# A change to a kernel

A Trainium2 kernel in raw Bass. Each change is traced through the code before it is run; then its result is given, and at the end why.

## The inputs

The reference program's inputs, by name, type and shape:

~~~text
r_x: int32 [4096, 40]
L0_rec_lin_table: float32 [100000, 1]
L0_rec_V_table: float32 [100000, 64]
L0_rec_W1: float32 [64, 64]
L0_rec_b1: float32 [64]
L0_rec_W2: float32 [64, 1]
L0_rec_b2: float32 [1]
L0_rec_Wf: float32 [64, 1]
L0_rec_bf: float32 [1]
~~~

## The kernel

This version passes the check below.

~~~python
from contextlib import ExitStack
import concourse.bass as bass
from concourse import mybir
ALU = mybir.AluOpType
ACT = mybir.ActivationFunctionType
F32 = mybir.dt.float32
F32R = mybir.dt.float32r
I32 = mybir.dt.int32
AX_X = mybir.AxisListType.X
P = 128
BANK = 512
HALVES = 2
def attentional_fm(nc, x_idx, lin_first, lin_last, W1, b1, W2, b2, Wf, bf, out):
    G, _, FH = x_idx.shape
    F = FH // HALVES
    K = W1.shape[0]
    ROW = K + 1
    ND = F // 2 + 1
    NSK = F // 2 - 1
    FPC = BANK // P
    NQ = ND * F // FPC
    CPT = 5
    NT = NQ // CPT
    FPT = CPT * FPC
    TRING = 3
    HRING = 10
    STEP = 4
    NS = -(-NQ // STEP)
    SLOTS = 32 // HALVES
    NB = -(-NS // SLOTS)
    QPAD = NS * STEP
    NET = F // FPC
    FX = F + F // 2
    NTAIL = 18
    SKEW = NSK * 2 * F
    LRING = 2
    SOFTMAX_AT = {9: (0, 1, 2), 13: (3, 4, 5), 16: (6, 7, 8), 19: (9, 10, 11), 22: (12,), 23: (13, 14, 15, 16, 17)}
    whole = {0, 5, 9, 13, 16, 19, 22, NT - 1}
    assert 2 * K == P and NQ % CPT == 0 and NT % TRING == 0 and NT % LRING == 0 and NQ % HRING == 0
    assert F % FPT == 0 and FPT * 2 == F and NQ % 3 == 0
    assert lin_first.shape[1] == lin_last.shape[1] == ROW
    with ExitStack() as ctx:
        def sb(name, shape, dt=F32):
            return ctx.enter_context(nc.sbuf_tensor(name, shape, dt))
        def sem(name):
            return ctx.enter_context(nc.semaphore(name))
        w1_diag = sb("w1_diag", [P, P])
        w1_hi = sb("w1_hi", [P, P], F32R)
        w1_lo = sb("w1_lo", [P, P], F32R)
        w2_slot = sb("w2_slot", [P, SLOTS * 32])
        wf_slot = sb("wf_slot", [P, SLOTS * 32])
        w2_col = sb("w2_col", [P, 1])
        wf_col = sb("wf_col", [P, 1])
        b1_col = sb("b1_col", [P, 1])
        b2_col = sb("b2_col", [P, 1])
        bf_col = sb("bf_col", [P, 1])
        ident = sb("ident", [P, P])
        idx = sb("idx", [P, FH], I32)
        gate = sb("gate", [P, 2])
        raw = sb("raw", [P, F, HALVES * ROW])
        et = sb("et", [P, 2, F * P])
        prod = sb("prod", [P, TRING, FPT * P])
        prod_hi = sb("prod_hi", [P, TRING, FPT * P], F32R)
        prod_lo = sb("prod_lo", [P, LRING, FPT * P], F32R)
        hid = sb("hid", [P, HRING, BANK])
        stage = sb("stage", [P, 2, BANK])
        pair = sb("pair", [P, 2, HALVES, QPAD * FPC])
        back = sb("back", [P, HALVES, SKEW + F])
        mx = sb("mx", [P, 2, HALVES, F])
        mrow = sb("mrow", [P, HALVES, FX])
        zn = sb("zn", [P, 3, 2 * HALVES, F])
        rz = sb("rz", [P, HALVES, F])
        share = sb("share", [P, HALVES, F])
        inter = sb("inter", [P, G * HALVES])
        linear = sb("linear", [P, G * HALVES])
        logit = sb("logit", [P, 2, G * HALVES])
        prob = sb("prob", [P, G * HALVES])
        y_rows = sb("y_rows", [G * HALVES, P])
        ps = ctx.enter_context(nc.psum_tensor("ps", [P, 8, BANK], F32))
        Z, S, D, T = (0, 1, 2), (3, 4), (5, 6), 7
        w_zero = sem("w_zero")
        w_loaded = sem("w_loaded")
        w_ready = sem("w_ready")
        w1_rounded = sem("w1_rounded")
        id_ready = sem("id_ready")
        gate_done = sem("gate_done")
        idx_loaded = sem("idx_loaded")
        first_rows = [sem(f"first_rows{i}") for i in range(NET)]
        gathered = sem("gathered")
        lin_done = sem("lin_done")
        et_done = sem("et_done")
        et_copied = sem("et_copied")
        prod_ready = sem("prod_ready")
        hi_ready = sem("hi_ready")
        lo_ready = sem("lo_ready")
        prod_used = sem("prod_used")
        z_done = sem("z_done")
        hid_ready = sem("hid_ready")
        block_done = sem("block_done")
        block_staged = sem("block_staged")
        sg_done = sem("sg_done")
        sg_copied = sem("sg_copied")
        tail = sem("tail")
        row_max = sem("row_max")
        slot_zero = sem("slot_zero")
        exp_done = sem("exp_done")
        logit_ready = sem("logit_ready")
        prob_ready = sem("prob_ready")
        y_turned = sem("y_turned")
        y_ready = sem("y_ready")
        stored = sem("stored")
        block = ctx.enter_context(nc.Block())
        def wait(eng, s, value):
            if not isinstance(value, int) or value > 0:
                eng.wait_ge(s, value)
        def over_groups(eng, body):
            body(0, True, False)
            with eng.Fori(1, G - 1) as g:
                body(g, False, False)
            body(G - 1, False, True)
        def parity(g):
            return g % 2 if isinstance(g, int) else g & 1
        def skewable(t):
            return t[:, :, 0:SKEW].rearrange("p h (d x) -> p h d x", x=2 * F)
        def skewed(t):
            return t[:, :, F - 1:F - 1 + NSK * (2 * F - 1)].rearrange("p h (d x) -> p h x d", x=2 * F - 1)[:, :, 0:F, :]
        STAGE_AT = {18: 0, 33: 1, 48: 2}
        STAGE_LAST_AT = 2
        TURN_AT = {31: (0, 0), 32: (0, 1), 42: (1, 0), 43: (1, 1), 51: (2, 0), 52: (2, 1)}
        TURN_LAST_AT = {4: 0, 7: 1}
        ET_AT = {k: i for i, k in enumerate((22, 23, 25, 26, 27, 28, 36, 37, 38, 41))}
        LIN_AT = 28
        LOAD_AT = 0
        EXP_AT = {17: 1, 21: 0}
        assert NB == 4 and len(ET_AT) == NET
        for at, n in STAGE_AT.items():
            assert SLOTS * (n + 1) <= at < SLOTS * (n + 2) - 1
            assert all(k < at for k, (m, _) in TURN_AT.items() if m < n) and all(k > at for k, (m, _) in TURN_AT.items() if m == n)
        def split_before(g, j):
            return g * (NT - len(whole)) + len([t for t in range(j) if t not in whole])
        def rows_there(eng, n):
            if isinstance(n, int) and n == 0:
                for s in first_rows:
                    eng.wait_ge(s, 16 * FPC * HALVES)
            else:
                eng.wait_ge(gathered, n * (16 * FH))
        @block.sync
        def _(sp):
            sp.wait_ge(w_zero, 1)
            for h in range(HALVES):
                half = slice(K * h, K * (h + 1))
                sp.dma_start(w1_diag[half, half], W1).then_inc(w_loaded, 16)
                sp.dma_start(w2_col[half, :], W2).then_inc(w_loaded, 16)
                sp.dma_start(wf_col[half, :], Wf).then_inc(w_loaded, 16)
                sp.dma_start(b1_col[half, :], b1.rearrange("(a o) -> a o", o=1)).then_inc(w_loaded, 16)
            sp.dma_start(b2_col[:], b2.rearrange("(a o) -> a o", o=1).to_broadcast([P, 1])).then_inc(w_loaded, 16)
            sp.dma_start(bf_col[:], bf.rearrange("(a o) -> a o", o=1).to_broadcast([P, 1])).then_inc(w_loaded, 16)
            sp.dma_start(idx[:], x_idx[0]).then_inc(idx_loaded, 16)
            sp.wait_ge(y_ready, 1)
            sp.dma_start(out.rearrange("(c p) -> c p", p=P), y_rows[:]).then_inc(stored, 16)
            sp.wait_ge(stored, 16)
        @block.gpsimd
        def _(pool):
            nc.gpsimd.memset(gate[:], 0.0).then_inc(gate_done, 1)
            pool.wait_ge(gate_done, 1)
            nc.gpsimd.memset(w1_diag[:], 0.0).then_inc(w_zero, 1)
            def gather(g, first=False):
                pool.wait_ge(idx_loaded, g * 16 + 16)
                pool.wait_ge(gate_done, g + 1)
                nc.gpsimd.tensor_tensor(gate[:, 1:2], gate[:, 0:1], gate[:, 0:1], ALU.add).then_inc(gate_done, 1)
                for r in range(FH):
                    nc.gpsimd.indirect_dma_start(
                        out=raw[:, r // HALVES, ROW * (r % HALVES):ROW * (r % HALVES + 1)], out_offset=None,
                        in_=(lin_first, lin_last)[r % HALVES],
                        in_offset=bass.IndirectOffsetOnAxis(ap=idx[:, r:r + 1], axis=0)).then_inc(
                            first_rows[r // (FPC * HALVES)] if first else gathered, 16)
            nc.gpsimd.memset(ident[:], 0.0).then_inc(w_zero, 1)
            pool.wait_ge(w_zero, 2)
            nc.gpsimd.affine_select(out=ident[:], in_=ident[:], compare_op=ALU.not_equal, fill=1.0, base=0,
                                    pattern=[[-1, P]], channel_multiplier=1).then_inc(id_ready, 1)
            gather(0, first=True)
            with pool.Fori(1, G) as g:
                gather(g)
        @block.tensor
        def _(pe):
            def turn_embeddings(n, i):
                if isinstance(n, int) and n == 0:
                    pe.wait_ge(first_rows[i], 16 * FPC * HALVES)
                else:
                    if i == 0:
                        pe.wait_ge(gathered, n * (16 * FH))
                    before = len([k for k in TURN_AT if k < min(k for k in ET_AT if ET_AT[k] == i)])
                    wait(pe, sg_copied, (n - 1) * (4 * NB) + 2 * before)
                wait(pe, et_copied, n * NET + i)
                for j in range(FPC):
                    f = FPC * i + j
                    mm = nc.tensor.transpose(ps[:, T, P * j:P * (j + 1)], raw[:, f, 1:1 + HALVES * K], ident[:])
                mm.then_inc(et_done, 1)
            def hidden(g, k):
                for q in range(STEP * k, min(STEP * k + STEP, NQ)):
                    j, at = q // CPT, slice(BANK * (q % CPT), BANK * (q % CPT + 1))
                    if q % CPT == 0 and j not in whole:
                        pe.wait_ge(lo_ready, split_before(g, j) + 1)
                    if q >= 3:
                        pe.wait_ge(hid_ready, g * NQ + (q - 2))
                    z = ps[:, Z[q % 3], :]
                    if j in whole:
                        mm = nc.tensor.matmul(z, w1_diag[:], prod[:, j % TRING, at], start=True, stop=True)
                    else:
                        hi, lo = prod_hi[:, j % TRING, at], prod_lo[:, j % LRING, at]
                        nc.tensor.matmul(z, w1_hi[:], hi, start=True, stop=False)
                        nc.tensor.matmul(z, w1_hi[:], lo, start=False, stop=False)
                        mm = nc.tensor.matmul(z, w1_lo[:], hi, start=False, stop=True)
                    mm.then_inc(z_done, 1)
            def dots(g, k):
                n, t = k // SLOTS, k % SLOTS
                if t == 0:
                    wait(pe, block_staged, g * (2 * NB) + 2 * (n - 1))
                for c, q in enumerate(range(STEP * k, min(STEP * k + STEP, NQ))):
                    if q % CPT == 0:
                        pe.wait_ge(prod_ready, g * NT + (q // CPT + 1))
                    mm = nc.tensor.matmul(ps[32 * c:32 * c + 32, D[n % 2], :], wf_slot[:, 32 * t:32 * t + 32],
                                          prod[:, (q // CPT) % TRING, BANK * (q % CPT):BANK * (q % CPT + 1)],
                                          start=(t == 0), stop=(t == slots_of(n, c) - 1))
                    if q % CPT == CPT - 1:
                        mm.then_inc(prod_used, 1)
            def scores(g, k):
                n, t = k // SLOTS, k % SLOTS
                qs = range(STEP * k, min(STEP * k + STEP, NQ))
                pe.wait_ge(hid_ready, g * NQ + (qs[-1] + 1))
                for c, q in enumerate(qs):
                    mm = nc.tensor.matmul(ps[32 * c:32 * c + 32, S[n % 2], :], w2_slot[:, 32 * t:32 * t + 32],
                                          hid[:, q % HRING, :], start=(t == 0), stop=(t == slots_of(n, c) - 1))
                if t == SLOTS - 1 or k == NS - 1:
                    mm.then_inc(block_done, 1)
            def slots_of(n, c):
                return len([k for k in range(SLOTS * n, min(SLOTS * n + SLOTS, NS)) if STEP * k + c < NQ])
            def turn_block(g, n, which, after_et):
                pe.wait_ge(block_staged, g * (2 * NB) + (2 * n + which + 1))
                wait(pe, sg_copied, g * (4 * NB) + (4 * n + 2 * which))
                pe.wait_ge(et_copied, after_et)
                for j in range(FPC):
                    mm = nc.tensor.transpose(ps[:, T, P * j:P * (j + 1)], stage[:, which, P * j:P * (j + 1)], ident[:])
                mm.then_inc(sg_done, 1)
            def body(g, first, last):
                dots(g, 0)
                for k in range(NS):
                    hidden(g, k)
                    if k + 1 < NS - 1:
                        dots(g, k + 1)
                    if k > 0:
                        scores(g, k - 1)
                    if not first and k in TURN_LAST_AT:
                        turn_block(g - 1, NB - 1, TURN_LAST_AT[k], g * NET + NET)
                    if k in TURN_AT:
                        n, which = TURN_AT[k]
                        later = 0 if last else len([e for e in ET_AT if e < k])
                        turn_block(g, n, which, g * NET + (NET + later))
                    if not last and k in ET_AT:
                        turn_embeddings(g + 1, ET_AT[k])
                dots(g, NS - 1)
                scores(g, NS - 1)
            pe.wait_ge(id_ready, 1)
            for i in range(NET):
                turn_embeddings(0, i)
            pe.wait_ge(w_loaded, 16 * (4 * HALVES + 2))
            pe.wait_ge(w_ready, 2 * HALVES + 1)
            over_groups(pe, body)
            for which in range(2):
                turn_block(G - 1, NB - 1, which, G * NET)
            pe.wait_ge(prob_ready, 1)
            nc.tensor.transpose(ps[0:G * HALVES, T, 0:P], prob[:], ident[:]).then_inc(y_turned, 1)
        @block.scalar
        def _(act):
            def copy_embeddings(n, i):
                act.wait_ge(et_done, n * NET + (i + 1))
                home = et[:, bass.ds(parity(n), 1), :].rearrange("p a x -> p (a x)")
                nc.scalar.copy(home[:, BANK * i:BANK * (i + 1)], ps[:, T, :]).then_inc(et_copied, 1)
            def round_tile(g, j):
                act.wait_ge(prod_ready, g * NT + (j + 1))
                wait(act, z_done, g * NQ + CPT * (j - TRING + 1))
                nc.scalar.copy(prod_hi[:, j % TRING, :], prod[:, j % TRING, :]).then_inc(hi_ready, 1)
            def stage_block(g, n):
                act.wait_ge(block_done, g * NB + (n + 1))
                wait(act, sg_done, g * (2 * NB) + 2 * n)
                nc.scalar.copy(stage[:, 0, :], ps[:, S[n % 2], :]).then_inc(block_staged, 1)
                nc.scalar.copy(stage[:, 1, :], ps[:, D[n % 2], :]).then_inc(block_staged, 1)
            def unpack_block(g, n, which):
                slots = min(SLOTS, NS - SLOTS * n)
                act.wait_ge(sg_done, g * (2 * NB) + (2 * n + which + 1))
                if n == 0 and which == 0:
                    wait(act, tail, g * NTAIL)
                src = ps[:, T, :].rearrange("p (i c h t) -> p i c h t", i=FPC, c=STEP, h=HALVES)
                for h in range(HALVES):
                    a = SLOTS * STEP * FPC * n
                    to = pair[:, which, h, a:a + slots * STEP * FPC].rearrange("p (t c i) -> p i c t", c=STEP, i=FPC)
                    if which == 0:
                        nc.scalar.activation(to, src[:, :, :, h, 0:slots], ACT.Identity,
                                             bias=b2_col[:, 0:1]).then_inc(sg_copied, 1)
                    else:
                        nc.scalar.copy(to, src[:, :, :, h, 0:slots]).then_inc(sg_copied, 1)
            def exponentials(g, which):
                if which == 1:
                    act.wait_ge(tail, g * NTAIL + 6)
                    v = skewable(back)[:, :, :, 0:F]
                else:
                    act.wait_ge(tail, g * NTAIL + 7)
                    v = pair[:, 0, :, 0:ND * F]
                nc.scalar.activation(v, v, ACT.Exp).then_inc(exp_done, 1)
            def load_indices(n):
                act.wait_ge(lin_done, n * 1)
                nc.scalar.dma_start(idx[:], x_idx[bass.ds(n, 1)].rearrange("a p f -> (a p) f")).then_inc(idx_loaded, 16)
            def body(g, first, last):
                for k in range(NS):
                    if not last and k == LOAD_AT:
                        load_indices(g + 1)
                    if k == 0:
                        round_tile(g, 1)
                    for q in range(STEP * k, min(STEP * k + STEP, NQ)):
                        act.wait_ge(z_done, g * NQ + (q + 1))
                        nc.scalar.activation(hid[:, q % HRING, :], ps[:, Z[q % 3], :], ACT.Relu,
                                             bias=b1_col[:, 0:1]).then_inc(hid_ready, 1)
                    for j in range(2, NT):
                        if j not in whole and (CPT * (j - 2) + 2) // STEP == k:
                            round_tile(g, j)
                    if k in STAGE_AT:
                        stage_block(g, STAGE_AT[k])
                    if k in TURN_AT:
                        unpack_block(g, *TURN_AT[k])
                    if not first:
                        if k == STAGE_LAST_AT:
                            stage_block(g - 1, NB - 1)
                        if k in TURN_LAST_AT:
                            unpack_block(g - 1, NB - 1, TURN_LAST_AT[k])
                        if k in EXP_AT:
                            exponentials(g - 1, EXP_AT[k])
                    if not last and k in ET_AT:
                        copy_embeddings(g + 1, ET_AT[k])
            act.wait_ge(w_loaded, 16 * (4 * HALVES + 2))
            nc.scalar.copy(w1_hi[:], w1_diag[:]).then_inc(w1_rounded, 1)
            for i in range(NET):
                copy_embeddings(0, i)
            over_groups(act, body)
            stage_block(G - 1, NB - 1)
            for which in range(2):
                unpack_block(G - 1, NB - 1, which)
            exponentials(G - 1, 1)
            exponentials(G - 1, 0)
            act.wait_ge(logit_ready, 1)
            nc.scalar.activation(prob[:], logit[:, 1, :], ACT.Sigmoid, bias=bf_col[:, 0:1]).then_inc(prob_ready, 1)
        @block.vector
        def _(dve):
            def product(g, j):
                d, i0 = (j * FPT) // F, (j * FPT) % F
                if j == 0:
                    dve.wait_ge(et_copied, g * NET + NET)
                wait(dve, prod_used, g * NT + (j - TRING + 1))
                if (j - TRING) % NT in whole:
                    wait(dve, z_done, g * NQ + CPT * (j - TRING + 1))
                home = et[:, bass.ds(parity(g), 1), :].rearrange("p a x -> p (a x)")
                straight = min(FPT, F - i0 - d)
                for a, b, to in ((0, straight, i0 + d), (straight, FPT, 0)):
                    if a < b:
                        ins = nc.vector.tensor_tensor(prod[:, j % TRING, P * a:P * b], home[:, P * (i0 + a):P * (i0 + b)],
                                                      home[:, P * to:P * (to + b - a)], ALU.mult)
                ins.then_inc(prod_ready, 1)
            def rest_of_tile(g, j):
                dve.wait_ge(hi_ready, split_before(g, j) + 1)
                wait(dve, z_done, g * NQ + CPT * (j - LRING + 1))
                dve.wait_ge(prod_ready, g * NT + (j + 1))
                nc.vector.tensor_tensor(prod_lo[:, j % LRING, :], prod[:, j % TRING, :],
                                        prod_hi[:, j % TRING, :].bitcast(F32), ALU.subtract).then_inc(lo_ready, 1)
            def linear_part(n):
                rows_there(dve, n)
                nc.vector.tensor_reduce(linear[:, bass.ds(n * HALVES, HALVES)],
                                        raw[:, :, 0:HALVES * ROW:HALVES * ROW - 1].rearrange("p f h -> p h f"), AX_X,
                                        ALU.add).then_inc(lin_done, 1)
            def diagonals(which, a, b):
                return pair[:, which, :, F * a:F * b].rearrange("p h (d i) -> p h d i", i=F)
            def softmax_step(g, s):
                def after(step):
                    dve.wait_ge(tail, g * NTAIL + (step + 1))
                once, again = skewable(back)[:, :, :, 0:F], skewable(back)[:, :, :, F:2 * F]
                if s == 0:
                    dve.wait_ge(sg_copied, g * (NB * 4) + NB * 4)
                    ins = nc.vector.tensor_copy(once, diagonals(0, 1, NSK + 1))
                elif s == 1:
                    ins = nc.vector.tensor_copy(again, diagonals(0, 1, NSK + 1))
                elif s == 2:
                    ins = nc.vector.tensor_reduce(mx[:, 0], diagonals(0, 0, ND).rearrange("p h d i -> p h i d"), AX_X,
                                                  ALU.max)
                elif s == 3:
                    after(1)
                    ins = nc.vector.tensor_reduce(mx[:, 1], skewed(back), AX_X, ALU.max)
                elif s == 4:
                    after(3)
                    nc.vector.tensor_tensor(mrow[:, :, 0:F], mx[:, 0], mx[:, 1], ALU.max).then_inc(row_max, 1)
                    dve.wait_ge(row_max, g + 1)
                    ins = nc.vector.tensor_copy(mrow[:, :, F:FX], mrow[:, :, 0:FX - F])
                elif s == 5:
                    after(4)
                    row_of = bass.AP(tensor=mrow[:].tensor, offset=1, ap=[[HALVES * FX, P], [FX, HALVES], [1, NSK], [1, F]])
                    ins = nc.vector.tensor_tensor(once, diagonals(0, 1, NSK + 1), row_of, ALU.subtract)
                elif s == 6:
                    after(5)
                    ins = nc.vector.tensor_tensor(diagonals(0, 0, ND), diagonals(0, 0, ND),
                                                  mrow[:, :, 0:F].unsqueeze(2).to_broadcast([P, HALVES, ND, F]),
                                                  ALU.subtract)
                elif s == 7:
                    dve.wait_ge(exp_done, g * 2 + 1)
                    ins = nc.vector.tensor_copy(again, once)
                elif s == 8:
                    after(7)
                    ins = nc.vector.tensor_reduce(zn[:, 1, 0:HALVES], skewed(back), AX_X, ALU.add)
                elif s == 9:
                    after(8)
                    ins = nc.vector.tensor_tensor(once, once, diagonals(1, 1, NSK + 1), ALU.mult)
                elif s == 10:
                    after(9)
                    ins = nc.vector.tensor_copy(again, once)
                elif s == 11:
                    after(10)
                    ins = nc.vector.tensor_reduce(zn[:, 1, HALVES:2 * HALVES], skewed(back), AX_X, ALU.add)
                elif s == 12:
                    dve.wait_ge(exp_done, g * 2 + 2)
                    ins = nc.vector.tensor_tensor(pair[:, 1, :, 0:ND * F], pair[:, 0, :, 0:ND * F],
                                                  pair[:, 1, :, 0:ND * F], ALU.mult)
                elif s == 13:
                    after(12)
                    v = pair[:, :, :, 0:ND * F].rearrange("p w h x -> p (w h) x").rearrange("p w (d i) -> p w i d", i=F)
                    ins = nc.vector.tensor_reduce(zn[:, 0], v, AX_X, ALU.add)
                elif s == 14:
                    after(13)
                    ins = nc.vector.tensor_tensor(zn[:, 2], zn[:, 0], zn[:, 1], ALU.add)
                elif s == 15:
                    after(14)
                    ins = nc.vector.reciprocal(rz[:], zn[:, 2, 0:HALVES])
                elif s == 16:
                    after(15)
                    ins = nc.vector.tensor_tensor(share[:], zn[:, 2, HALVES:2 * HALVES], rz[:], ALU.mult)
                elif s == 17:
                    after(16)
                    ins = nc.vector.tensor_reduce(inter[:, bass.ds(g * HALVES, HALVES)], share[:], AX_X, ALU.add)
                ins.then_inc(tail, 1)
            def body(g, first, last):
                for j in range(NT):
                    product(g, j)
                    if j > 0 and j - 1 not in whole:
                        rest_of_tile(g, j - 1)
                    if not first:
                        for s in SOFTMAX_AT.get(j, ()):
                            softmax_step(g - 1, s)
                    if not last and j == LIN_AT:
                        linear_part(g + 1)
            dve.wait_ge(w1_rounded, 1)
            nc.vector.tensor_tensor(w1_lo[:], w1_diag[:], w1_hi[:].bitcast(F32), ALU.subtract).then_inc(w_ready, 1)
            nc.vector.memset(w2_slot[:], 0.0).then_inc(slot_zero, 1)
            nc.vector.memset(wf_slot[:], 0.0).then_inc(slot_zero, 1)
            dve.wait_ge(slot_zero, 2)
            dve.wait_ge(w_loaded, 16 * (4 * HALVES + 2))
            for slot, col in ((w2_slot, w2_col), (wf_slot, wf_col)):
                for h in range(HALVES):
                    half = slice(K * h, K * (h + 1))
                    to = bass.AP(tensor=slot[:].tensor, offset=K * h * SLOTS * 32 + SLOTS * h,
                                 ap=[[SLOTS * 32, K], [33, SLOTS]])
                    nc.vector.tensor_copy(to, col[half, 0:1].to_broadcast([K, SLOTS])).then_inc(w_ready, 1)
            linear_part(0)
            over_groups(dve, body)
            for s in range(NTAIL):
                softmax_step(G - 1, s)
            dve.wait_ge(tail, G * NTAIL)
            dve.wait_ge(lin_done, G)
            nc.vector.tensor_tensor(logit[:, 1, :], inter[:], linear[:], ALU.add).then_inc(logit_ready, 1)
            dve.wait_ge(y_turned, 1)
            nc.vector.tensor_copy(y_rows[:], ps[0:G * HALVES, T, 0:P]).then_inc(y_ready, 1)
def kernel(**inputs):
    import numpy as np
    import concourse.bacc as bacc
    from concourse.bass_utils import run_bass_kernel_spmd
    x = np.asarray(inputs["r_x"])
    batch, fields = x.shape
    groups = batch // (HALVES * P)
    x = x.reshape(groups, HALVES, P, fields).transpose(0, 2, 3, 1).reshape(groups, P, fields * HALVES)
    V, lin = inputs["L0_rec_V_table"], inputs["L0_rec_lin_table"]
    arrays = {"x_idx": x, "lin_first": np.concatenate([lin, V], axis=1), "lin_last": np.concatenate([V, lin], axis=1)}
    for name in ("W1", "b1", "W2", "b2", "Wf", "bf"):
        arrays[name] = inputs["L0_rec_" + name]
    arrays = {n: np.ascontiguousarray(a) for n, a in arrays.items()}
    nc = bacc.Bacc("TRN2", target_bir_lowering=False, num_devices=1)
    args = [nc.dram_tensor(n, a.shape, mybir.dt.from_np(a.dtype), kind="ExternalInput").ap() for n, a in arrays.items()]
    args.append(nc.dram_tensor("y", (batch,), F32, kind="ExternalOutput").ap())
    attentional_fm(nc, *args)
    r = run_bass_kernel_spmd(nc, [arrays], core_ids=[0])
    return r.results[0]["y"]
~~~

## The check

Each version is built for the chip and then run in the instruction-level simulator with its race detector on. The run must end, and the outputs must be finite and agree with the reference within bounds. A version can fail by a data race, a semaphore race, a deadlock, NaN or inf, wrong values, a read of memory that it has not written, or a refusal by the build. The simulator fills memory that was never written with NaN and refuses most reads of bytes that still belong to an earlier tile.

## Change 1, to the kernel above

~~~diff
--- before.py
+++ after.py
@@ -22,6 +22,7 @@
     CPT = 5
     NT = NQ // CPT
     FPT = CPT * FPC
+    SIDES = F // FPT
     TRING = 3
     HRING = 10
     STEP = 4
@@ -36,8 +37,11 @@
     LRING = 2
     SOFTMAX_AT = {9: (0, 1, 2), 13: (3, 4, 5), 16: (6, 7, 8), 19: (9, 10, 11), 22: (12,), 23: (13, 14, 15, 16, 17)}
     whole = {0, 5, 9, 13, 16, 19, 22, NT - 1}
+    own = set()
+    ROUND_CUT = 3
+    ROUND_AT = (2, 4)
     assert 2 * K == P and NQ % CPT == 0 and NT % TRING == 0 and NT % LRING == 0 and NQ % HRING == 0
-    assert F % FPT == 0 and FPT * 2 == F and NQ % 3 == 0
+    assert SIDES == 2 and SIDES * FPT == F and NT == SIDES * ND and NQ % 3 == 0
     assert lin_first.shape[1] == lin_last.shape[1] == ROW
     with ExitStack() as ctx:
         def sb(name, shape, dt=F32):
@@ -92,6 +96,7 @@
         et_copied = sem("et_copied")
         prod_ready = sem("prod_ready")
         hi_ready = sem("hi_ready")
+        own_hi = sem("own_hi")
         lo_ready = sem("lo_ready")
         prod_used = sem("prod_used")
         z_done = sem("z_done")
@@ -128,16 +133,22 @@
         STAGE_LAST_AT = 2
         TURN_AT = {31: (0, 0), 32: (0, 1), 42: (1, 0), 43: (1, 1), 51: (2, 0), 52: (2, 1)}
         TURN_LAST_AT = {4: 0, 7: 1}
+        FIRST_ET_AT = {2: 6, 4: 7, 6: 8, 8: 9}
         ET_AT = {k: i for i, k in enumerate((22, 23, 25, 26, 27, 28, 36, 37, 38, 41))}
         LIN_AT = 28
-        LOAD_AT = 0
+        FIRST_LIN_AT = 7
+        LOAD_AT, FIRST_LOAD_AT = 0, 9
         EXP_AT = {17: 1, 21: 0}
-        assert NB == 4 and len(ET_AT) == NET
+        assert NB == 4 and len(ET_AT) == NET and FIRST_LIN_AT < LIN_AT
         for at, n in STAGE_AT.items():
             assert SLOTS * (n + 1) <= at < SLOTS * (n + 2) - 1
             assert all(k < at for k, (m, _) in TURN_AT.items() if m < n) and all(k > at for k, (m, _) in TURN_AT.items() if m == n)
         def split_before(g, j):
             return g * (NT - len(whole)) + len([t for t in range(j) if t not in whole])
+        def own_before(g, j):
+            return g * len(own) + len([t for t in own if t < j])
+        def pieces_before(g, j):
+            return g * (2 * (NT - len(whole) - len(own))) + 2 * len([t for t in range(j) if t not in whole and t not in own])
         def rows_there(eng, n):
             if isinstance(n, int) and n == 0:
                 for s in first_rows:
@@ -250,6 +261,8 @@
                         dots(g, k + 1)
                     if k > 0:
                         scores(g, k - 1)
+                    if first and k in FIRST_ET_AT:
+                        turn_embeddings(0, FIRST_ET_AT[k])
                     if not first and k in TURN_LAST_AT:
                         turn_block(g - 1, NB - 1, TURN_LAST_AT[k], g * NET + NET)
                     if k in TURN_AT:
@@ -261,7 +274,7 @@
                 dots(g, NS - 1)
                 scores(g, NS - 1)
             pe.wait_ge(id_ready, 1)
-            for i in range(NET):
+            for i in range(NET - len(FIRST_ET_AT)):
                 turn_embeddings(0, i)
             pe.wait_ge(w_loaded, 16 * (4 * HALVES + 2))
             pe.wait_ge(w_ready, 2 * HALVES + 1)
@@ -276,10 +289,12 @@
                 act.wait_ge(et_done, n * NET + (i + 1))
                 home = et[:, bass.ds(parity(n), 1), :].rearrange("p a x -> p (a x)")
                 nc.scalar.copy(home[:, BANK * i:BANK * (i + 1)], ps[:, T, :]).then_inc(et_copied, 1)
-            def round_tile(g, j):
-                act.wait_ge(prod_ready, g * NT + (j + 1))
-                wait(act, z_done, g * NQ + CPT * (j - TRING + 1))
-                nc.scalar.copy(prod_hi[:, j % TRING, :], prod[:, j % TRING, :]).then_inc(hi_ready, 1)
+            def round_piece(g, j, piece):
+                if piece == 0:
+                    act.wait_ge(prod_ready, g * NT + (j + 1))
+                    wait(act, z_done, g * NQ + CPT * (j - TRING + 1))
+                at = slice(0, BANK * ROUND_CUT) if piece == 0 else slice(BANK * ROUND_CUT, BANK * CPT)
+                nc.scalar.copy(prod_hi[:, j % TRING, at], prod[:, j % TRING, at]).then_inc(hi_ready, 1)
             def stage_block(g, n):
                 act.wait_ge(block_done, g * NB + (n + 1))
                 wait(act, sg_done, g * (2 * NB) + 2 * n)
@@ -312,21 +327,25 @@
                 nc.scalar.dma_start(idx[:], x_idx[bass.ds(n, 1)].rearrange("a p f -> (a p) f")).then_inc(idx_loaded, 16)
             def body(g, first, last):
                 for k in range(NS):
-                    if not last and k == LOAD_AT:
+                    if not last and k == (FIRST_LOAD_AT if first else LOAD_AT):
                         load_indices(g + 1)
-                    if k == 0:
-                        round_tile(g, 1)
+                    if k == 0 and 1 not in own:
+                        for piece in range(2):
+                            round_piece(g, 1, piece)
                     for q in range(STEP * k, min(STEP * k + STEP, NQ)):
                         act.wait_ge(z_done, g * NQ + (q + 1))
                         nc.scalar.activation(hid[:, q % HRING, :], ps[:, Z[q % 3], :], ACT.Relu,
                                              bias=b1_col[:, 0:1]).then_inc(hid_ready, 1)
-                    for j in range(2, NT):
-                        if j not in whole and (CPT * (j - 2) + 2) // STEP == k:
-                            round_tile(g, j)
+                        j = q // CPT + 2
+                        for piece in range(2):
+                            if ROUND_AT[piece] == q % CPT and j < NT and j not in whole and j not in own:
+                                round_piece(g, j, piece)
                     if k in STAGE_AT:
                         stage_block(g, STAGE_AT[k])
                     if k in TURN_AT:
                         unpack_block(g, *TURN_AT[k])
+                    if first and k in FIRST_ET_AT:
+                        copy_embeddings(0, FIRST_ET_AT[k])
                     if not first:
                         if k == STAGE_LAST_AT:
                             stage_block(g - 1, NB - 1)
@@ -338,7 +357,7 @@
                         copy_embeddings(g + 1, ET_AT[k])
             act.wait_ge(w_loaded, 16 * (4 * HALVES + 2))
             nc.scalar.copy(w1_hi[:], w1_diag[:]).then_inc(w1_rounded, 1)
-            for i in range(NET):
+            for i in range(NET - len(FIRST_ET_AT)):
                 copy_embeddings(0, i)
             over_groups(act, body)
             stage_block(G - 1, NB - 1)
@@ -351,8 +370,11 @@
         @block.vector
         def _(dve):
             def product(g, j):
-                d, i0 = (j * FPT) // F, (j * FPT) % F
-                if j == 0:
+                side, d = divmod(j, ND)
+                i0 = side * FPT
+                if isinstance(g, int) and g == 0:
+                    dve.wait_ge(et_copied, min(NET, -(-(i0 + FPT + d) // FPC)))
+                elif j == 0:
                     dve.wait_ge(et_copied, g * NET + NET)
                 wait(dve, prod_used, g * NT + (j - TRING + 1))
                 if (j - TRING) % NT in whole:
@@ -364,8 +386,15 @@
                         ins = nc.vector.tensor_tensor(prod[:, j % TRING, P * a:P * b], home[:, P * (i0 + a):P * (i0 + b)],
                                                       home[:, P * to:P * (to + b - a)], ALU.mult)
                 ins.then_inc(prod_ready, 1)
+            def round_tile(g, j):
+                dve.wait_ge(prod_ready, g * NT + (j + 1))
+                wait(dve, z_done, g * NQ + CPT * (j - TRING + 1))
+                nc.vector.tensor_copy(prod_hi[:, j % TRING, :], prod[:, j % TRING, :]).then_inc(own_hi, 1)
             def rest_of_tile(g, j):
-                dve.wait_ge(hi_ready, split_before(g, j) + 1)
+                if j in own:
+                    dve.wait_ge(own_hi, own_before(g, j) + 1)
+                else:
+                    dve.wait_ge(hi_ready, pieces_before(g, j) + 2)
                 wait(dve, z_done, g * NQ + CPT * (j - LRING + 1))
                 dve.wait_ge(prod_ready, g * NT + (j + 1))
                 nc.vector.tensor_tensor(prod_lo[:, j % LRING, :], prod[:, j % TRING, :],
@@ -375,20 +404,28 @@
                 nc.vector.tensor_reduce(linear[:, bass.ds(n * HALVES, HALVES)],
                                         raw[:, :, 0:HALVES * ROW:HALVES * ROW - 1].rearrange("p f h -> p h f"), AX_X,
                                         ALU.add).then_inc(lin_done, 1)
-            def diagonals(which, a, b):
-                return pair[:, which, :, F * a:F * b].rearrange("p h (d i) -> p h d i", i=F)
+            def diagonals(which, side, a, b):
+                at = ND * FPT * side
+                return pair[:, which, :, at + FPT * a:at + FPT * b].rearrange("p h (d i) -> p h d i", i=FPT)
+            def on_side(view, side):
+                return view[..., FPT * side:FPT * (side + 1)]
             def softmax_step(g, s):
                 def after(step):
                     dve.wait_ge(tail, g * NTAIL + (step + 1))
                 once, again = skewable(back)[:, :, :, 0:F], skewable(back)[:, :, :, F:2 * F]
+                sides = range(SIDES)
                 if s == 0:
                     dve.wait_ge(sg_copied, g * (NB * 4) + NB * 4)
-                    ins = nc.vector.tensor_copy(once, diagonals(0, 1, NSK + 1))
+                    for side in sides:
+                        ins = nc.vector.tensor_copy(on_side(once, side), diagonals(0, side, 1, NSK + 1))
                 elif s == 1:
-                    ins = nc.vector.tensor_copy(again, diagonals(0, 1, NSK + 1))
+                    for side in sides:
+                        ins = nc.vector.tensor_copy(on_side(again, side), diagonals(0, side, 1, NSK + 1))
                 elif s == 2:
-                    ins = nc.vector.tensor_reduce(mx[:, 0], diagonals(0, 0, ND).rearrange("p h d i -> p h i d"), AX_X,
-                                                  ALU.max)
+                    for side in sides:
+                        ins = nc.vector.tensor_reduce(on_side(mx[:, 0], side),
+                                                      diagonals(0, side, 0, ND).rearrange("p h d i -> p h i d"), AX_X,
+                                                      ALU.max)
                 elif s == 3:
                     after(1)
                     ins = nc.vector.tensor_reduce(mx[:, 1], skewed(back), AX_X, ALU.max)
@@ -399,13 +436,17 @@
                     ins = nc.vector.tensor_copy(mrow[:, :, F:FX], mrow[:, :, 0:FX - F])
                 elif s == 5:
                     after(4)
-                    row_of = bass.AP(tensor=mrow[:].tensor, offset=1, ap=[[HALVES * FX, P], [FX, HALVES], [1, NSK], [1, F]])
-                    ins = nc.vector.tensor_tensor(once, diagonals(0, 1, NSK + 1), row_of, ALU.subtract)
+                    for side in sides:
+                        row_of = bass.AP(tensor=mrow[:].tensor, offset=FPT * side + 1,
+                                         ap=[[HALVES * FX, P], [FX, HALVES], [1, NSK], [1, FPT]])
+                        ins = nc.vector.tensor_tensor(on_side(once, side), diagonals(0, side, 1, NSK + 1), row_of,
+                                                      ALU.subtract)
                 elif s == 6:
                     after(5)
-                    ins = nc.vector.tensor_tensor(diagonals(0, 0, ND), diagonals(0, 0, ND),
-                                                  mrow[:, :, 0:F].unsqueeze(2).to_broadcast([P, HALVES, ND, F]),
-                                                  ALU.subtract)
+                    for side in sides:
+                        own_row = on_side(mrow[:, :, 0:F], side).unsqueeze(2).to_broadcast([P, HALVES, ND, FPT])
+                        ins = nc.vector.tensor_tensor(diagonals(0, side, 0, ND), diagonals(0, side, 0, ND), own_row,
+                                                      ALU.subtract)
                 elif s == 7:
                     dve.wait_ge(exp_done, g * 2 + 1)
                     ins = nc.vector.tensor_copy(again, once)
@@ -414,7 +455,9 @@
                     ins = nc.vector.tensor_reduce(zn[:, 1, 0:HALVES], skewed(back), AX_X, ALU.add)
                 elif s == 9:
                     after(8)
-                    ins = nc.vector.tensor_tensor(once, once, diagonals(1, 1, NSK + 1), ALU.mult)
+                    for side in sides:
+                        ins = nc.vector.tensor_tensor(on_side(once, side), on_side(once, side),
+                                                      diagonals(1, side, 1, NSK + 1), ALU.mult)
                 elif s == 10:
                     after(9)
                     ins = nc.vector.tensor_copy(again, once)
@@ -427,8 +470,10 @@
                                                   pair[:, 1, :, 0:ND * F], ALU.mult)
                 elif s == 13:
                     after(12)
-                    v = pair[:, :, :, 0:ND * F].rearrange("p w h x -> p (w h) x").rearrange("p w (d i) -> p w i d", i=F)
-                    ins = nc.vector.tensor_reduce(zn[:, 0], v, AX_X, ALU.add)
+                    for side in sides:
+                        v = pair[:, :, :, ND * FPT * side:ND * FPT * (side + 1)].rearrange("p w h x -> p (w h) x")
+                        ins = nc.vector.tensor_reduce(on_side(zn[:, 0], side), v.rearrange("p w (d i) -> p w i d", i=FPT),
+                                                      AX_X, ALU.add)
                 elif s == 14:
                     after(13)
                     ins = nc.vector.tensor_tensor(zn[:, 2], zn[:, 0], zn[:, 1], ALU.add)
@@ -445,11 +490,15 @@
             def body(g, first, last):
                 for j in range(NT):
                     product(g, j)
+                    if j in own:
+                        round_tile(g, j)
                     if j > 0 and j - 1 not in whole:
                         rest_of_tile(g, j - 1)
                     if not first:
                         for s in SOFTMAX_AT.get(j, ()):
                             softmax_step(g - 1, s)
+                    if first and j == FIRST_LIN_AT:
+                        linear_part(0)
                     if not last and j == LIN_AT:
                         linear_part(g + 1)
             dve.wait_ge(w1_rounded, 1)
@@ -464,7 +513,6 @@
                     to = bass.AP(tensor=slot[:].tensor, offset=K * h * SLOTS * 32 + SLOTS * h,
                                  ap=[[SLOTS * 32, K], [33, SLOTS]])
                     nc.vector.tensor_copy(to, col[half, 0:1].to_broadcast([K, SLOTS])).then_inc(w_ready, 1)
-            linear_part(0)
             over_groups(dve, body)
             for s in range(NTAIL):
                 softmax_step(G - 1, s)
~~~

### Trace

1. The diff in order.
   - Constants: `SIDES`, `own` (empty set), `ROUND_CUT = 3`, `ROUND_AT = (2, 4)`, new asserts.
   - A semaphore `own_hi`. Tables `FIRST_ET_AT`, `FIRST_LIN_AT = 7`, `FIRST_LOAD_AT = 9`. Helpers `own_before`, `pieces_before`.
   - PE: six embedding chunks turned before the loop, chunks 6 to 9 at k = 2, 4, 6, 8 of group 0 (bank 7, `et_done`).
   - ACT: `round_piece` replaces `round_tile` (two increments of `hi_ready` per tile), placed between Relus. First index load moved to k = 9. Four late `copy_embeddings(0, i)`.
   - DVE: `product` uses `divmod(j, ND)`, with new `et_copied` waits. `rest_of_tile` waits on pieces. Softmax steps 0, 1, 2, 5, 6, 9, 13 are cut by side. `linear_part(0)` moves to j = 7.

2. Sizes. FPC = 4, FPT = 20 and F = 2·20 = 40, so ND = 21, NSK = 19, NQ = 210, NT = 42, NS = 53, NET = 10, FX = 60. The asserts read SIDES = 2, 2·20 = 40, 42 = 2·21: true. No SBUF tensor grows. `own` is empty, so DVE `round_tile` is never emitted and `own_hi` is never waited on.

3. Product indices. j = 0 gives side 0, d = 0; j = 20 gives side 0, d = 20, `straight = min(20, 20) = 20`, reading fields 20..39. j = 21 gives side 1, d = 0. j = 30 has d = 9: straight = 11 reads 29..39, then nine from 0. j = 41 has d = 20: straight = 0, the first piece is skipped and the second reads 0..19. All in bounds, and `ins` is set each time.

4. Are fields present in group 0? The wait is ceil((i0 + 20 + d)/4): j = 0 needs 5 chunks, j = 1..4 need 6, j = 5 needs 7, j = 9 needs 8, j = 13 needs 9, j = 17 and on need 10. The highest field read is i0 + 19 + d before wrap, so each count covers it. Later groups wait for all ten at j = 0. Late copies write et columns that no admitted product reads.

5. Can the late chunks deadlock? Chunk 6 is turned at the end of PE k = 2. Before it PE needs `dots(3)` (q up to 15, tile 3, six chunks), `hidden(2)` (tile 2 from q = 10) and `scores(1)`. Rest of tile 2 needs pieces issued after q = 2 and q = 4, and follows product 3, whose waits are `prod_used` 1 and `z_done` 5. Product 5, the first to need chunk 6, is first asked directly by PE at q = 25, `dots(6)` in k = 5. Chunk 7 (k = 4) is for tile 9 at q = 45; chunk 8 (k = 6) for tile 13 at q = 65; chunk 9 (k = 8) for tile 17 at q = 85. Each comes early enough.

6. Bank 7. `wait(pe, et_copied, n * NET + i)` orders each transpose after the prior copy, and `et_done` i + 1 orders the copy after it. `turn_block` first uses the bank at k = 31, after sixteen copies (group 0's ten and six of group 1's). No collision.

7. raw and idx reuse. Does gather(1) overwrite rows that late transposes still read? ACT issues `load_indices(1)` at k = 9, after `copy_embeddings(0, 9)` at k = 8, which waited `et_done` 10. That load also waits `lin_done` 1, and `linear_part(0)` waited every `first_rows`, so all group-0 gathers have landed and released idx. Pool waits `idx_loaded` 32 before gathering. The chain covers PE, DVE and the old DMAs. At 16 per DMA, each row semaphore gets 8 gathers = 128, and nothing else raises it.

8. Does ACT block at k = 9 on `lin_done`? DVE reaches j = 7 after product 7 (`prod_used` 5, from `dots(6)` in PE k = 5) and rest 6 (pieces after q = 22 and 24, `z_done` 25). None needs ACT k = 9. The gathers of group 0 need nothing from the loop. Closed.

9. Rounding pieces. Piece 0 covers columns 0..1535, piece 1 covers 1536..2559, together 2560 = FPT·P. Of 42 tiles 34 are split, giving 68 increments per group; `pieces_before(g, 1) + 2` = 68g + 2, and for tile 2 it is 68g + 4. ACT issues j = 1 before q = 0, then ascending tiles, so counts match. DVE therefore sees both pieces before subtracting. PE learns of them by `lo_ready`, whose `split_before` count is unchanged. Slot reuse waits `z_done` for tile j − 3 at piece 0, which precedes piece 1 on the same queue; the Trainium skill states ACT is strict FIFO.

10. Does a blocked piece inside the Relu loop stall PE fatally? ACT stands after q = 5(j−2)+2 waiting for product j. That needs dots of tile j − 3, last chunk q − 3, issued before `hidden(k)`; `z_done` through q − 3; and rest j − 2, whose second piece was issued at q − 8. For j = 4: q = 12, product 4 needs tile 1 dots (q = 9). Softmax waits sit earlier: step 0 at j = 9 needs the unpack at k = 7; step 7 at j = 16 needs ACT k = 17, while tile 17 is rounded at q = 77 (k = 19); step 12 at j = 22 needs k = 21, while tile 23 is rounded at q = 107. For ACT k = 17, q ≤ 71 is tile 14, whose rest precedes product 16. At k = 21, q ≤ 87 is tile 17. No cycle.

11. prod reuse. Product j overwrites tile j − 3. A split tile's ACT reads are both behind the `hi_ready` wait in its rest; a whole tile has the `z_done` wait; dots have `prod_used`. For j = 2 of g > 0, tile 41 is whole and the wait is 210g.

12. Pair layout. Unpack puts q at 4q + i, so tile j starts at 20j = 20(21·side + d). `diagonals` starts at 420·side + 20a: matches. Side 1 ends at 840, inside 848, all written before step 0.

13. Step 5. once[d', i] belongs to partner (i + d' + 1) mod 40. `row_of` indexes 20·side + 1 + d' + i, at most 21 + 18 + 19 = 58 < 60; entry 58 copies 18. Correct. Step 3's skewed read takes 39 + x + 79d', i.e. partner x − d' − 1 in the doubled row; both sides of `once` and `again` are written in steps 0 and 1.

14. Do two-instruction steps with one increment race? The sides write disjoint halves, and `ins.then_inc(tail, 1)` sits on the later one; the Trainium skill gives VectorE a strict FIFO queue, and its warning about same-engine reads applies only to dependent ones, which keep their `after` waits. Step 4 waits tail 4, covering both halves of step 2; step 6 waits step 5; step 9 waits step 8; step 14 waits both of step 13. Shapes: step 2 out [P,2,20]; step 13 in [P,4,20,21] out [P,4,20]; step 6 broadcast [P,2,21,20]. All SBUF on VectorE, start partition 0.

15. The index `view[..., a:b]` is a new form on an access pattern; no printed line shows its support, so it stays a small build risk rather than a finding.

16. No fault was found. The riskiest new access is gather(1) over raw while group-0 transposes are late; `FIRST_LOAD_AT` 9 behind the copy at k = 8, with `act.wait_ge(lin_done, n * 1)`, closes it. The forecast is a pass.

Verdict before the run: it passes the check (chance of passing: 90 in 100).

### Result

The version passed the check.

## Why change 1 passed

A near version deadlocked:

~~~text
DeadlockException: Deadlock detected!
simulate(): machine quiescent with 39 timeline(s) still parked — deadlock:
  core 0 I-331: parked on SemWait { wait: SyncWait { sync_type: semaphore, id: 106, ant_name: Some("idx_loaded"), wait_mode: sem_ge_reg, wait_value: None, wait_reg: Some("Pool_tmp_327") }, receive_overhead_ns: 8 }
  core 0 I-5525: parked on SemWait { wait: SyncWait { sync_type: semaphore, id: 121, ant_name: Some("prod_ready"), wait_mode: sem_ge_imm, wait_value: Some(2), wait_reg: None }, receive_overhead_ns: 8 }
[cut]
~~~

From that version to this one:

~~~diff
--- before.py
+++ after.py
@@ -134,8 +134,8 @@
         TURN_AT = {31: (0, 0), 32: (0, 1), 42: (1, 0), 43: (1, 1), 51: (2, 0), 52: (2, 1)}
         TURN_LAST_AT = {4: 0, 7: 1}
-        FIRST_ET_AT = {0: 5, 3: 6, 6: 7, 8: 8, 11: 9}
+        FIRST_ET_AT = {2: 6, 4: 7, 6: 8, 8: 9}
         ET_AT = {k: i for i, k in enumerate((22, 23, 25, 26, 27, 28, 36, 37, 38, 41))}
         LIN_AT = 28
-        FIRST_LIN_AT = 6
+        FIRST_LIN_AT = 7
         LOAD_AT, FIRST_LOAD_AT = 0, 9
         EXP_AT = {17: 1, 21: 0}
@@ -148,4 +148,6 @@
         def own_before(g, j):
             return g * len(own) + len([t for t in own if t < j])
+        def pieces_before(g, j):
+            return g * (2 * (NT - len(whole) - len(own))) + 2 * len([t for t in range(j) if t not in whole and t not in own])
         def rows_there(eng, n):
             if isinstance(n, int) and n == 0:
@@ -393,5 +395,5 @@
                     dve.wait_ge(own_hi, own_before(g, j) + 1)
                 else:
-                    dve.wait_ge(hi_ready, 2 * (split_before(g, j) - own_before(g, j)) + 2)
+                    dve.wait_ge(hi_ready, pieces_before(g, j) + 2)
                 wait(dve, z_done, g * NQ + CPT * (j - LRING + 1))
                 dve.wait_ge(prod_ready, g * NT + (j + 1))
~~~

The easiest place to break is the first ACT action of group 0. At k = 0, before any Relu, ACT runs `round_piece(g, 1, piece)`, which waits `prod_ready` 2. Product 1 has side 0, d = 1, so `min(NET, -(-(i0 + FPT + d) // FPC))` gives 6 chunks. `for i in range(NET - len(FIRST_ET_AT))` with four entries copies chunks 0 to 5 before the loop, so product 1 can run. Chunk 6 is first needed by product 5, and is copied at the end of k = 2.

The near version had five entries, so only chunks 0 to 4 were copied first, and chunk 5 came at the end of k = 0. ACT waited for product 1, DVE waited for `et_copied` 6, and that copy stood behind ACT's wait. PE cannot turn chunk 5 either: in `hidden(g, 0)` at q = 3 it waits `hid_ready` 1, and ACT has issued no Relu. Had it passed that, `dots(g, 1)` would wait `prod_ready` 2 at q = 5, still ahead of chunk 5. The message shows `prod_ready` parked at 2, which by this order is ACT's wait. Pool's `idx_loaded` wait follows, since `load_indices(1)` sits at k = 9.

With `own` empty, `pieces_before` gives the same values as the old expression. `FIRST_LIN_AT` plays no part in this ring. The deadlock rule comes from the code's queue order.

On a chip. No chip run of this version is shown, and a pass in the simulator leaves that open.

The trace in hindsight. The forecast was right. Step 4 decided it: "j = 1..4 need 6", met by the six chunks before the loop. Step 5 placed the late chunks correctly, but tested mainly PE's demands. The ACT wait on product 1 ahead of every Relu, one side of the near version's ring, was never closed by name; step 9 only notes that tile 1 is rounded before q = 0. Step 7 also matters: the near table put chunk 9 at k = 11, after the load at k = 9, so gather(1) could overwrite `raw` before that transpose (not run). The passing version copies chunk 9 at k = 8. The result settles step 15's doubt about `view[..., a:b]` in the build.

To carry over. When startup transfers are deferred into a pipelined loop, count those each early consumer needs, and check that no queue waits for a consumer ahead of its own part of a deferred transfer which that consumer needs.
